# A change to a kernel

A Trainium2 kernel in Tile for eight cores. Each change is traced through the code before it is run; then its result is given, and at the end why.

## The inputs

From the reference program:

~~~python
kernel_name = 'mk_macaron_d1_jaxref_r8_033e99'
~~~

The reference program's inputs, by name, type and shape, before any split over the cores:

~~~text
L0_attn_x: bfloat16 [4, 1024, 128]
L0_attn_norm1_w: bfloat16 [128]
L0_attn_in_proj_w: bfloat16 [548, 128]
L0_attn_conv_w: bfloat16 [288, 4]
L0_attn_conv_b: bfloat16 [288]
L0_attn_A_log: bfloat16 [4, 16]
L0_attn_dt_bias: bfloat16 [4]
L0_attn_D: bfloat16 [4]
L0_attn_out_proj_w: bfloat16 [128, 256]
L0_attn_norm2_w: bfloat16 [128]
L0_attn_gate_w: bfloat16 [352, 128]
L0_attn_up_w: bfloat16 [352, 128]
L0_attn_down_w: bfloat16 [128, 352]
L0_ffn_sw1: bfloat16 [128, 256]
L0_ffn_sw2: bfloat16 [128, 256]
L0_ffn_sw3: bfloat16 [256, 128]
L0_ffn_ew1: bfloat16 [8, 128, 256]
L0_ffn_ew2: bfloat16 [8, 128, 256]
L0_ffn_ew3: bfloat16 [8, 256, 128]
L0_ffn_rw: bfloat16 [128, 8]
L0_ffn_rb: bfloat16 [8]
~~~

## The kernel

This version passes the check below.

~~~python
import numpy as np
import concourse.bass as bass
import concourse.tile as tile
from concourse import mybir
from contextlib import ExitStack
F32 = mybir.dt.float32
BF16 = mybir.dt.bfloat16
U8 = mybir.dt.uint8
AF = mybir.ActivationFunctionType
ALU = mybir.AluOpType
AX = mybir.AxisListType
GROUPS = [list(range(8))]
PI = float(np.pi)
TH_MAX = 190.0
MAGIC = 12582912.0
NH = 256
def input_shard_spec():
    return {"L0_attn_x": (("core_a", "core_b"), "hbm", None)}
def run(*gens):
    gens = list(gens)
    while gens:
        for g in list(gens):
            try:
                next(g)
            except StopIteration:
                gens.remove(g)
def kernel(tc, ins, outs):
    with ExitStack() as st:
        _body(tc, ins, outs, st)
def _body(tc, ins, outs, st):
    nc = tc.nc
    out = outs[0]
    I = {k.replace("L0_attn_", "").replace("L0_ffn_", ""): v[tuple([slice(None)] * len(v.shape))] for k, v in ins.items()}
    cp = st.enter_context(tc.sbuf_pool(name="const", bufs=1))
    wp = st.enter_context(tc.sbuf_pool(name="wts", bufs=1))
    sp = st.enter_context(tc.sbuf_pool(name="act", bufs=1))
    hp = st.enter_context(tc.sbuf_pool(name="hid", bufs=4))
    pp = st.enter_context(tc.psum_pool(name="ps", bufs=2))
    ve, se, ge, te = nc.vector, nc.scalar, nc.gpsimd, nc.tensor
    PB = {"g": 2, "G": 1, "acc": 1, "h1": 2, "h2": 2}
    def ps(tag, name, shape=(128, 512), dt=F32):
        return pp.tile(list(shape), dt, tag=tag, name=name, bufs=PB[tag])
    def S(name, shape, dt=F32):
        return sp.tile(list(shape), dt, name=name)
    def C(name, shape, dt=F32):
        return cp.tile(list(shape), dt, name=name)
    ET = mybir.EngineType
    st.enter_context(tc.manual_schedule(engines={ET.PE, ET.Activation, ET.DVE, ET.Pool}))
    se.preload_act_table_set("silu_and_others")
    wrm = C("wrm", (128, 512), BF16)
    ve.memset(wrm[:], 1.0)
    def warm(n, tag):
        wps = ps(tag, "wps")
        for _ in range(n):
            te.matmul(wps[:], lhsT=wrm[:, 0:128], rhs=wrm[:], start=True, stop=True)
    warm(4, "g")
    pid = ve.partition_id()
    prev = ve.snap((pid // 2) * 2)
    pidv = ve.snap(pid)
    dma = nc.sync.dma_start
    x_sb = [S(f"x_sb{h}", (128, 2, 128), BF16) for h in range(2)]
    xview = I["x"][0].rearrange("(h p i) d -> h p i d", h=2, i=2)
    for h in range(2):
        dma(out=x_sb[h][:], in_=xview[h])
    rw_b = C("rw_b", (128, 8), BF16)
    dma(out=rw_b[:], in_=I["rw"])
    rb_b = C("rb_b", (128, 8), BF16)
    dma(out=rb_b[:], in_=I["rb"].partition_broadcast(128))
    ipw = I["in_proj_w"]
    cw_b = C("cw_b", (96, 3, 4), BF16)
    dma(out=cw_b[:], in_=I["conv_w"].rearrange("(j p) k -> p j k", p=96))
    wx = wp.tile([96, 3, 128], BF16, name="wx")
    dma(out=wx[:], in_=ipw[256:544, :].rearrange("(j p) d -> p j d", p=96))
    prm_b = C("prm_b", (128, 4), BF16)
    dma(out=prm_b[:, 0:1], in_=I["norm1_w"].unsqueeze(1))
    w1 = wp.tile([128, 9, 256], BF16, name="w1")
    w2 = wp.tile([128, 9, 256], BF16, name="w2")
    w3 = wp.tile([128, 9, 2, 128], BF16, name="w3")
    dma(out=w1[:, 0, :], in_=I["sw1"])
    dma(out=w2[:, 0, :], in_=I["sw2"])
    dma(out=w3[:, 0], in_=I["sw3"].rearrange("(j p) d -> p j d", p=128))
    def load_experts(a, b):
        dma(out=w1[:, 1 + a:1 + b, :], in_=I["ew1"][a:b].rearrange("e p h -> p e h"))
        dma(out=w2[:, 1 + a:1 + b, :], in_=I["ew2"][a:b].rearrange("e p h -> p e h"))
        dma(out=w3[:, 1 + a:1 + b].rearrange("p e j d -> p (e j) d"),
            in_=I["ew3"][a:b].rearrange("e (j p) d -> p (e j) d", p=128))
    load_experts(0, 2)
    load_experts(2, 5)
    load_experts(5, 8)
    cb = C("cb", (1, 288), BF16)
    dma(out=cb[:], in_=I["conv_b"].unsqueeze(0))
    wz = wp.tile([128, 2, 128], BF16, name="wz")
    dma(out=wz[:], in_=ipw[0:256, :].rearrange("(j p) d -> p j d", p=128))
    wd4 = C("wd4", (4, 129), BF16)
    dma(out=wd4[:, 0:128], in_=ipw[544:548, :])
    dma(out=wd4[:, 128:129], in_=I["dt_bias"].unsqueeze(1))
    al64 = C("al64", (64, 1), BF16)
    dma(out=al64[:], in_=I["A_log"].rearrange("h (n o) -> (h n) o", o=1))
    D_b = C("D_b", (128, 4), BF16)
    dma(out=D_b[:], in_=I["D"].partition_broadcast(128))
    dma(out=prm_b[:, 1:2], in_=I["norm2_w"].unsqueeze(1))
    gun = wp.tile([88, 2, 4, 128], BF16, name="gun")
    for q, nm in enumerate(("gate_w", "up_w")):
        dma(out=gun[:, q], in_=I[nm].rearrange("(j p) d -> p j d", p=88))
    dnn = wp.tile([128, 352], BF16, name="dnn")
    dma(out=dnn[:], in_=I["down_w"])
    won = wp.tile([128, 256], BF16, name="won")
    dma(out=won[:], in_=I["out_proj_w"])
    W = type("W", (), {})()
    ones = C("ones", (128, 128))
    ge.memset(ones[:], 1.0)
    mhalf = C("mhalf", (128, 8))
    ge.memset(mhalf[:], -0.5)
    phalf = C("phalf", (128, 8))
    ge.memset(phalf[:], 0.5)
    idf = C("idf", (128, 128))
    ge.affine_select(out=idf[:], in_=ones[:], compare_op=ALU.is_equal, fill=0.0, base=0,
                     pattern=[[-1, 128]], channel_multiplier=1)
    idb = C("idb", (128, 128), BF16)
    cmat = C("cmat", (128, 128))
    ge.tensor_scalar(out=cmat[:], in0=idf[:], scalar1=-1.0 / 128, scalar2=None, op0=ALU.add)
    rwf = C("rwf", (128, 8))
    rbf = C("rbf", (128, 8))
    def consts_a():
        W.hm = C("hm", (128, 4))
        ge.affine_select(out=W.hm[:], in_=ones[:, 0:4], compare_op=ALU.is_ge, fill=0.0, base=0,
                         pattern=[[-32, 4]], channel_multiplier=1)
        ge.affine_select(out=W.hm[:], in_=W.hm[:], compare_op=ALU.is_ge, fill=0.0, base=31,
                         pattern=[[32, 4]], channel_multiplier=-1)
        W.imr = C("imr", (128, 4))
        ge.affine_select(out=W.imr[:], in_=W.hm[:], compare_op=ALU.is_ge, fill=0.0, base=-16,
                         pattern=[[-32, 4]], channel_multiplier=1)
    def consts_b():
        zz = C("zz", (128, 64))
        ge.memset(zz[:], 0.0)
        zv = zz[:].rearrange("p (h n) -> p h n", h=4)
        W.Pm = C("Pm", (128, 4, 2, 16))
        ge.affine_select(out=W.Pm[:, :, 0, :], in_=zv, compare_op=ALU.not_equal, fill=1.0, base=-16,
                         pattern=[[-32, 4], [-1, 16]], channel_multiplier=1)
        ge.affine_select(out=W.Pm[:, :, 1, :], in_=zv, compare_op=ALU.not_equal, fill=-1.0, base=0,
                         pattern=[[-32, 4], [-1, 16]], channel_multiplier=1)
        W.Pb = C("Pb", (128, 128), BF16)
        W.Bm = C("Bm", (128, 4, 16))
        ge.affine_select(out=W.Bm[:], in_=zv, compare_op=ALU.not_equal, fill=1.0, base=-16,
                         pattern=[[-32, 4], [-1, 16]], channel_multiplier=1)
        ge.affine_select(out=W.Bm[:], in_=W.Bm[:], compare_op=ALU.not_equal, fill=1.0, base=0,
                         pattern=[[-32, 4], [-1, 16]], channel_multiplier=1)
        W.par = C("par", (128, 4, 2))
        ge.affine_select(out=W.par[:], in_=ones[:, 0:8].rearrange("p (a b) -> p a b", b=2), compare_op=ALU.not_equal,
                         fill=0.0, base=0, pattern=[[0, 4], [1, 2]], channel_multiplier=0)
        sel4f = C("sel4f", (4, 128))
        ge.affine_select(out=sel4f[:], in_=ones[0:4, :], compare_op=ALU.is_ge, fill=0.0, base=0,
                         pattern=[[1, 128]], channel_multiplier=-32)
        W.sel4 = C("sel4", (4, 128), BF16)
        ge.affine_select(out=W.sel4[:], in_=sel4f[:], compare_op=ALU.is_ge, fill=0.0, base=31,
                         pattern=[[-1, 128]], channel_multiplier=32)
        W.sel64 = C("sel64", (64, 4, 2, 16), BF16)
        W.one = C("oneN", (128, NH))
        W.hh = [S(f"hh{h}", (128, 2, 132)) for h in range(2)]
        W.LL = S("LL", (128, 513))
        W.X = S("X", (128, 513), BF16)
        W.onb = C("onb", (1, 128), BF16)
        W.sc = [S(f"sc{h}", (128, 2, 4, 4, 32), BF16) for h in range(2)]
    def consts_c():
        ge.memset(W.one[:], 1.0)
        ge.memset(W.LL[:, 0:1], 0.0)
        W.e11 = C("e11", (128, 1))
        ge.memset(W.e11[:], 1e-11)
        W.e5 = C("e5", (128, 1))
        ge.memset(W.e5[:], 1e-5)
        W.tiny = C("tiny", (128, 1))
        ge.memset(W.tiny[:], 1e-30)
        for h in range(2):
            ge.memset(W.hh[h][:, :, 128:129], float(np.sqrt(128e-6)))
        ge.memset(W.onb[:], 1.0)
        ge.tensor_copy(out=W.sel64[:], in_=idf[0:64, 0:64].rearrange("p (h o n) -> p h o n", h=4, o=1).to_broadcast([64, 4, 2, 16]))
    def consts_d():
        ve.tensor_copy(out=W.Pb[:], in_=W.Pm[:].rearrange("p h r n -> p (h r n)"))
        W.im1 = C("im1", (128, 1))
        ve.reduce_sum(out=W.im1[:], in_=W.imr[:], axis=AX.X)
        W.im4 = C("im4", (128, 1))
        ve.tensor_scalar(out=W.im4[:], in0=W.im1[:], scalar1=PI / 4, scalar2=None, op0=ALU.mult)
        ve.tensor_copy(out=W.X[:, 0:1], in_=W.im1[:])
        W.odd = C("odd", (128, 1))
        ve.tensor_copy(out=W.odd[:], in_=W.par[:].rearrange("p a b -> p (a b)")[:, bass.ds(pidv, 1)])
        W.hmo = C("hmo", (128, 4))
        ve.tensor_scalar(out=W.hmo[:], in0=W.hm[:], scalar1=W.odd[:], scalar2=None, op0=ALU.mult)
    def rpow(dst, src, tag, eps, mul=1.0):
        n = src.shape[-1]
        t = S(f"rp{tag}", (128, n))
        ve.tensor_scalar(out=t[:], in0=src, scalar1=mul, scalar2=eps, op0=ALU.mult, op1=ALU.add)
        ge.tensor_tensor(out=dst, in0=t[:], in1=mhalf[:, 0:n], op=ALU.pow)
    def stats(src, tag):
        mv = S(f"mv{tag}", (128, 2, 2))
        bs = S(f"bs{tag}", (128, 2, 6))
        for i in range(2):
            ve.bn_stats(out=bs[:, i, :], in_=src[:, i, :])
        for i in range(2):
            ve.bn_aggr(out=mv[:, i, :], in_=bs[:, i, :])
        return mv
    class Half:
        pass
    prw = ps("G", "prw", (128, 8))
    def front(src, tag, acc, pt="g", H=None):
        H = H or Half()
        H.acc, H.first = acc
        raw = src.dtype == F32
        pR = ps("g", "pR", (128, NH), F32 if raw else BF16)
        for i in range(2):
            te.transpose(pR[:, 128 * i:128 * i + 128], src[:, i, :], idf[:] if raw else idb[:])
        mv = stats(src, tag)
        rs = S(f"rs{tag}", (128, 2))
        rpow(rs[:], mv[:, :, 1], tag, 1e-5)
        yield H
        xTf = S(f"xTf{tag}", (128, NH))
        se.copy(out=xTf[:], in_=pR[:])
        yield
        pl = ps(pt, "pl", (128, 16))
        for i in range(2):
            te.matmul(pl[:, 8 * i:8 * i + 8], lhsT=xTf[:, 128 * i:128 * i + 128], rhs=W.rwc[:], start=True, stop=True)
        yield
        xn = S(f"xn{tag}", (128, 2, 128), BF16)
        for i in range(2):
            ve.tensor_scalar(out=xn[:, i, :], in0=src[:, i, :], scalar1=mv[:, i, 0:1],
                             scalar2=rs[:, i:i + 1], op0=ALU.subtract, op1=ALU.mult)
        yield
        lg = S(f"lg{tag}", (128, 2, 8))
        for i in range(2):
            ve.scalar_tensor_tensor(out=lg[:, i, :], in0=pl[:, 8 * i:8 * i + 8], scalar=rs[:, i:i + 1], in1=rbf[:], op0=ALU.mult, op1=ALU.add)
        pT = ps("g", "pT", (128, NH), BF16)
        for i in range(2):
            te.transpose(pT[:, 128 * i:128 * i + 128], xn[:, i, :], idb[:])
        yield
        m8 = S(f"m8{tag}", (128, 2, 8))
        ve.max(out=m8[:, 0, :], in_=lg[:, 0, :])
        H.xTb = S(f"xTb{tag}", (128, NH), BF16)
        ve.tensor_copy(out=H.xTb[:], in_=pT[:])
        ve.max(out=m8[:, 1, :], in_=lg[:, 1, :])
        nsm = S(f"sm{tag}", (128, 2, 1))
        ve.scalar_tensor_tensor(out=nsm[:], in0=m8[:, :, 0:1], scalar=-1.0, in1=m8[:, :, 1:2], op0=ALU.mult, op1=ALU.subtract)
        th = S(f"th{tag}", (128, 2, 8))
        mk = S(f"mk{tag}", (128, 2, 8))
        for i in range(2):
            ve.tensor_scalar(out=mk[:, i, :], in0=lg[:, i, :], scalar1=m8[:, i, 1:2], scalar2=0.5, op0=ALU.is_ge, op1=ALU.mult)
        yield
        for i in range(2):
            se.activation(out=th[:, i, :], in_=lg[:, i, :], func=AF.Tanh, scale=2.0, bias=nsm[:, i, :])
        H.gt = S(f"gt{tag}", (128, 2, 8), BF16)
        ve.scalar_tensor_tensor(out=H.gt[:], in0=th[:], scalar=1.0, in1=mk[:], op0=ALU.add, op1=ALU.mult)
        H.xg, H.s1, H.hb, H.p1 = {0: H.xTb}, {}, {}, {}
        yield
    def e_gate(H, e, eng=None):
        if e == 0:
            return
        G = ps("G", "G", (128, NH))
        for i in range(2):
            te.matmul(G[:, 128 * i:128 * i + 128], lhsT=H.gt[:, i, e - 1:e].to_broadcast([128, 128]),
                      rhs=idb[:], start=True, stop=True)
        Gs = hp.tile([128, NH], BF16, tag="Gs", name="Gs")
        se.copy(out=Gs[:], in_=G[:])
        xg = hp.tile([128, NH], BF16, tag="xg", name="xg")
        (eng or ge).tensor_tensor(out=xg[:], in0=H.xTb[:], in1=Gs[:], op=ALU.mult)
        H.xg[e] = xg
    def e_h1m(H, e):
        H.p1[e] = h1 = ps("h1", "h1", (128, 2, NH))
        for j in range(2):
            te.matmul(h1[:, j, :], lhsT=w1[:, e, 128 * j:128 * j + 128], rhs=H.xTb[:], start=True, stop=True)
    def e_h1s(H, e):
        s1 = hp.tile([128, 2, NH], BF16, tag="s1", name="s1")
        se.activation(out=s1[:], in_=H.p1.pop(e)[:], func=AF.Silu)
        H.s1[e] = s1
    def e_h1(H, e):
        e_h1m(H, e)
        e_h1s(H, e)
    def e_h2(H, e):
        h2 = ps("h2", "h2", (128, 2, NH))
        for j in range(2):
            te.matmul(h2[:, j, :], lhsT=w2[:, e, 128 * j:128 * j + 128], rhs=H.xg[e][:], start=True, stop=True)
        hb = hp.tile([128, 2, NH], BF16, tag="hb", name="hb")
        ve.tensor_tensor(out=hb[:], in0=h2[:], in1=H.s1[e][:], op=ALU.mult)
        H.hb[e] = hb
    def e_out(H, e):
        for j in range(2):
            for i in range(2):
                te.matmul(H.acc[:, i, :], lhsT=H.hb[e][:, j, 128 * i:128 * i + 128], rhs=w3[:, e, j, :],
                          start=(H.first and e == 0 and j == 0 and i == 0), stop=(e == 8 and j == 1), skip_group_check=True)
    def moe_steps(HA, HB):
        seq = [(HA, e) for e in range(9)] + [(HB, e) for e in range(9)]
        e_h1(HA, 0)
        e_h1m(HA, 1)
        e_h2(HA, 0)
        e_gate(HA, 1, ve)
        e_h1s(HA, 1)
        e_h1m(HA, 2)
        e_gate(HA, 2)
        yield 0
        e_h2(HA, 1)
        e_gate(HA, 3)
        e_h1s(HA, 2)
        e_out(HA, 0)
        e_gate(HA, 4)
        yield 1
        n = len(seq)
        for k in range(2, n + 2):
            if k + 3 < 9:
                e_gate(*seq[k + 3])
            if k + 1 < n:
                e_h1(*seq[k + 1])
            if k < n:
                e_h2(*seq[k])
            if k > 2:
                e_out(*seq[k - 2])
            if 10 <= k + 2 < n:
                e_gate(*seq[k + 2])
            yield k
    def prep():
        prm = C("prm", (128, 2))
        ge.tensor_copy(out=prm[:, 0:1], in_=prm_b[:, 0:1])
        n1, n2 = prm[:, 0:1], prm[:, 1:2]
        W.WU = wp.tile([128, 4, 288], BF16, name="WU")
        wxs = wp.tile([96, 4, 3, 128], BF16, name="wxs")
        for k in range(4):
            ge.tensor_tensor(out=wxs[:, k], in0=wx[:], in1=cw_b[:, :, k:k + 1].to_broadcast([96, 3, 128]), op=ALU.mult)
        yield
        for k in range(4):
            b = ps("g", "wu", (128, 288))
            for j in range(3):
                te.matmul(b[:, 96 * j:96 * j + 96], lhsT=wxs[:, k, j, :], rhs=idb[0:96, 0:96], start=True, stop=True)
            yield
            ve.tensor_scalar(out=W.WU[:, k, :], in0=b[:], scalar1=n1, scalar2=None, op0=ALU.mult)
        W.WZ = wp.tile([128, 384], BF16, name="WZ")
        b = ps("g", "wzp", (128, 386))
        for j in range(2):
            te.matmul(b[:, 128 * j:128 * j + 128], lhsT=wz[:, j, :], rhs=idb[:], start=True, stop=True)
        te.matmul(b[:, 256:384], lhsT=wd4[:, 0:128], rhs=W.sel4[:], start=True, stop=True)
        te.matmul(b[:, 384:385], lhsT=W.sel4[:], rhs=wd4[:, 128:129], start=True, stop=True)
        te.matmul(b[:, 385:386], lhsT=W.sel64[:].rearrange("p h r n -> p (h r n)"), rhs=al64[:], start=True, stop=True)
        yield
        se.mul(out=W.WZ[:], in_=b[:, 0:384], mul=n1)
        W.rowp = C("rowp", (128, 2))
        ve.tensor_copy(out=W.rowp[:], in_=b[:, 384:386])
        W.nA = C("nA", (128, 1))
        ve.tensor_scalar(out=W.nA[:], in0=W.rowp[:, 1:2], scalar1=-1.0, scalar2=None, op0=ALU.mult)
        W.DI = wp.tile([128, 4, 4, 32], BF16, name="DI")
        ge.tensor_scalar(out=prm[:, 1:2], in0=prm_b[:, 1:2], scalar1=float(np.sqrt(128.0)), scalar2=None, op0=ALU.mult)
        yield
        ge.tensor_tensor(out=W.DI[:], in0=idf[:].rearrange("p (b o t) -> p b o t", b=4, o=1).to_broadcast([128, 4, 4, 32]),
                         in1=D_b[:].rearrange("p (a h o) -> p a h o", a=1, o=1).to_broadcast([128, 4, 4, 32]), op=ALU.mult)
        W.n2 = n2
        yield
    def prep_o():
        W.WD = wp.tile([128, 3, 128], BF16, name="WD")
        W.WO = wp.tile([128, 2, 128], BF16, name="WO")
        b = ps("G", "wdo", (128, 640), BF16)
        for j in range(2):
            te.transpose(b[:, 128 * j:128 * j + 128], won[:, 128 * j:128 * j + 128], idb[:])
            te.transpose(b[:, 256 + 128 * j:256 + 128 * j + 128], dnn[:, 128 * j:128 * j + 128], idb[:])
        te.transpose(b[0:96, 512:640], dnn[:, 256:352], idb[:])
        yield
        se.copy(out=W.WO[:], in_=b[:, 0:256].rearrange("p (j d) -> p j d", j=2))
        se.copy(out=W.WD[:, 0:2, :], in_=b[:, 256:512].rearrange("p (j d) -> p j d", j=2))
        se.copy(out=W.WD[0:96, 2, :], in_=b[0:96, 512:640])
        yield
    W.WG = wp.tile([128, 2, 352], BF16, name="WG")
    def prep_g(q):
        b = ps("G", "wg", (128, 352))
        for j in range(4):
            te.matmul(b[:, 88 * j:88 * j + 88], lhsT=gun[:, q, j, :], rhs=idb[0:88, 0:88], start=True, stop=True)
        ve.tensor_scalar(out=W.WG[:, q, :], in0=b[:], scalar1=W.n2, scalar2=None, op0=ALU.mult)
    accT = ps("acc", "acc1", (128, 2, 2, 128))
    fa, fb_ = front(x_sb[0], "a0", (accT[:, 0], True), "h2"), front(x_sb[1], "a1", (accT[:, 1], False))
    pr = prep()
    ve.tensor_copy(out=idb[:], in_=idf[:])
    W.Kz = [S(f"Kz{h}", (128, 2, 640), BF16) for h in range(2)]
    se.mul(out=W.Kz[0][:].rearrange("p i x -> p (i x)"), in_=ones[:, 0:1].to_broadcast([128, 1280]), mul=0.0)
    consts_a()
    consts_b()
    HA = next(fa)
    W.rwc = C("rwc", (128, 8))
    ve.tensor_scalar(out=rwf[:], in0=rw_b[:], scalar1=0.5, scalar2=None, op0=ALU.mult)
    HB = next(fb_)
    warm(1, "h1")
    te.matmul(prw[:], lhsT=cmat[:], rhs=rwf[:], start=True, stop=True)
    ve.tensor_scalar(out=rbf[:], in0=rb_b[:], scalar1=0.5, scalar2=None, op0=ALU.mult)
    next(fa)
    next(fb_)
    se.copy(out=W.rwc[:], in_=prw[:])
    next(fa)
    next(fa)
    next(fa)
    next(fb_)
    for i in range(2):
        se.mul(out=W.Kz[1][:, i], in_=ones[:, 0:1].to_broadcast([128, 640]), mul=0.0)
    next(pr)
    run(fa)
    consts_c()
    x1 = [None, None]
    xl = [None, None]
    xrT = S("xrT", (128, 515), BF16)
    M = [Half(), Half()]
    def m1(h, acc):
        x1[h] = S(f"x1_{h}", (128, 2, 128))
        ve.scalar_tensor_tensor(out=x1[h][:], in0=acc[:], scalar=0.5, in1=x_sb[h][:], op0=ALU.mult, op1=ALU.add)
        mv = stats(x1[h], f"b{h}")
        rr = S(f"rr{h}", (128, 2))
        rl = S(f"rl{h}", (128, 2))
        def lin():
            xl[h] = S(f"xl{h}", (128, 2, 128))
            for i in range(2):
                ge.tensor_scalar(out=xl[h][:, i, :], in0=x1[h][:, i, :], scalar1=mv[:, i, 0:1],
                                 scalar2=rl[:, i:i + 1], op0=ALU.subtract, op1=ALU.mult)
        if h == 0:
            rpow(rr[:], mv[:, :, 1], f"b2{h}", 1e-11, 1.0 + 1e-6)
        else:
            se.activation(out=rr[:], in_=mv[:, :, 1], func=AF.Ln, scale=1.0 + 1e-6, bias=W.e11[:])
            se.activation(out=rl[:], in_=mv[:, :, 1], func=AF.Ln, bias=W.e5[:])
            se.activation(out=rr[:], in_=rr[:], func=AF.Exp, scale=-0.5)
            se.activation(out=rl[:], in_=rl[:], func=AF.Exp, scale=-0.5)
            lin()
        yield
        xr = S(f"xr{h}", (128, 2, 128), BF16)
        pT = ps("g", "pTb", (128, NH), BF16)
        for i in range(2):
            ve.tensor_scalar(out=xr[:, i, :], in0=x1[h][:, i, :], scalar1=mv[:, i, 0:1],
                             scalar2=rr[:, i:i + 1], op0=ALU.subtract, op1=ALU.mult)
        yield
        for i in range(2):
            te.transpose(pT[:, 128 * i:128 * i + 128], xr[:, i, :], idb[:])
        yield
        if h == 1:
            M[h].hsend = S("hsend", (128, 4), BF16)
            ve.tensor_copy(out=M[h].hsend[:].rearrange("c (p i) -> c i p", i=2), in_=pT[:].rearrange("c (i p) -> c i p", i=2)[:, :, 126:128])
        ve.tensor_copy(out=xrT[:, 3 + NH * h:3 + NH * h + NH].rearrange("c (p i) -> c i p", i=2), in_=pT[:].rearrange("c (i p) -> c i p", i=2))
        yield
        if h == 0:
            rpow(rl[:], mv[:, :, 1], f"b1{h}", 1e-5)
            lin()
        yield
    ubc = [S(f"ubc{h}", (128, 2, 288), BF16) for h in range(2)]
    def p_b(tag):
        pu = ps(tag, "pu", (128, 288))
        te.matmul(pu[:], lhsT=W.onb[:], rhs=cb[:], start=True, stop=False)
        return pu
    def p_u(h, i, pu):
        for k in range(4):
            c0 = 128 * (2 * h + i) + k
            te.matmul(pu[:], lhsT=xrT[:, c0:c0 + 128], rhs=W.WU[:, k, :], start=False, stop=(k == 3))
    def m_z(h, tag="h2"):
        m = M[h]
        pz = ps(tag, "pz", (128, 2, NH))
        for j in range(2):
            te.matmul(pz[:, j, :], lhsT=W.WZ[:, 128 * j:128 * j + 128], rhs=xrT[:, 3 + NH * h:3 + NH * h + NH], start=True, stop=True)
        m.sz = S(f"sz{h}", (128, 2, NH), BF16)
        se.activation(out=m.sz[:], in_=pz[:], func=AF.Silu)
    pdt = [None, None]
    ev = [S(f"ev{h}", (128, NH)) for h in range(2)]
    def m_dt(h):
        pdt[h] = ps("g", "pdt", (128, NH))
        te.matmul(pdt[h][:], lhsT=W.WZ[:, 256:384], rhs=xrT[:, 3 + NH * h:3 + NH * h + NH], start=True, stop=True)
        ve.tensor_scalar(out=ev[h][:], in0=pdt[h][:], scalar1=W.rowp[:, 0:1], scalar2=40.0, op0=ALU.add, op1=ALU.min)
    bcx = S("bcx", (128, 4, 32))
    bc1 = S("bc1", (128, 32))
    def after_a():
        g = m1(0, HA.acc)
        next(g)
        yield
        yield
        next(g)
        yield
        next(g)
        yield
        next(g)
        yield
        m_dt(0)
        yield
        run(g)
        yield
    ag = after_a()
    for k in moe_steps(HA, HB):
        if k == 0:
            consts_d()
        if k >= 1:
            next(fb_, None)
        if k >= 4:
            next(pr, None)
        if k >= 10:
            next(ag, None)
    run(ag)
    run(pr)
    mx = m1(1, HB.acc)
    LL, X = W.LL, W.X
    tht = [S(f"tht{h}", (128, NH)) for h in range(2)]
    l1 = [S(f"l1{h}", (128, NH)) for h in range(2)]
    tau = [S(f"tau{h}", (128, NH)) for h in range(2)]
    ph = [S(f"ph{h}", (128, NH)) for h in range(2)]
    kk = [S(f"kk{h}", (128, NH)) for h in range(2)]
    eQ = [S(f"eQ{h}", (128, NH), BF16) for h in range(2)]
    eK = [S(f"eK{h}", (128, NH), BF16) for h in range(2)]
    dQ = [S(f"dQ{h}", (128, 8, 32)) for h in range(2)]
    dK = [S(f"dK{h}", (128, 8, 32)) for h in range(2)]
    mid = S("mid", (128, 16, 1))
    sA = C("sA", (128, 1))
    if True:
        se.preload_act_table_set("natural_log_exp_and_others")
        se.activation(out=sA[:], in_=W.rowp[:, 1:2], func=AF.Exp, scale=0.5)
        def dt_a(h):
            se.activation(out=ev[h][:], in_=ev[h][:], func=AF.Exp)
            se.activation(out=ev[h][:], in_=ev[h][:], func=AF.Ln, bias=1.0)
        def dt_t(h):
            ve.scalar_tensor_tensor(out=tht[h][:], in0=pdt[h][:], scalar=W.rowp[:, 0:1], in1=ev[h][:], op0=ALU.add, op1=ALU.max)
            ve.tensor_scalar(out=tht[h][:], in0=tht[h][:], scalar1=sA[:], scalar2=TH_MAX, op0=ALU.mult, op1=ALU.min)
        def dt_b(h):
            se.activation(out=l1[h][:], in_=tht[h][:], func=AF.Square)
            se.activation(out=l1[h][:], in_=l1[h][:], func=AF.Ln, bias=1.0)
        def dt_s(h):
            o = NH * h
            ve.tensor_tensor_scan(out=LL[:, 1 + o:1 + o + NH], data0=W.one[:], data1=l1[h][:],
                                  initial=(0.0 if h == 0 else LL[:, o:o + 1]), op0=ALU.mult, op1=ALU.add)
            LLv = LL[:, 1 + o:1 + o + NH].rearrange("p (c t) -> p c t", t=32)
            LLe = LL[:, o:o + NH].rearrange("p (c t) -> p c t", t=32)
            yield
            mv_ = LLv[:, :, 15:16].to_broadcast([128, 8, 32])
            ve.tensor_tensor(out=dQ[h][:], in0=LLv, in1=mv_, op=ALU.subtract)
            ge.tensor_tensor(out=dK[h][:], in0=LLe, in1=mv_, op=ALU.subtract)
            yield
            ve.tensor_copy(out=mid[:, 8 * h:8 * h + 8], in_=LLv[:, :, 15:16])
            yield
        def dt_k(h):
            ge.tensor_tensor(out=eK[h][:], in0=eK[h][:], in1=tht[h][:], op=ALU.mult)
        def dt_q(h):
            se.activation(out=eQ[h][:], in_=dQ[h][:].rearrange("p c t -> p (c t)"), func=AF.Exp, scale=-0.5)
        def dt_x(h):
            se.activation(out=eK[h][:], in_=dK[h][:].rearrange("p c t -> p (c t)"), func=AF.Exp, scale=0.5, bias=W.nA[:])
        dt_a(0)
        next(mx)
        pus = {ti: p_b("h1" if ti > 1 else "h2") for ti in (1, 2, 3, 0)}
        p_u(0, 1, pus[1])
        po_ = prep_o()
        next(po_)
        dt_t(0)
        next(mx)
        run(po_)
        dt_b(0)
        next(mx)
        warm(3, "G")
        next(mx)
        m_dt(1)
        hall = S("hall", (128, 8, 4), BF16)
        with tc.collective(replica_groups=GROUPS, shared_outs=[hall[:]], sems=1) as cc:
            (recv,) = cc.sems
            inc = cc.remote_dma_broadcast_einops(hall[:], M[1].hsend[:], remote_sem=recv, repeat="R p f -> S p R f")
            cc.wait_inc(recv, inc, acquire=[hall[:]])
        s0, s1_ = dt_s(0), dt_s(1)
        for ti in (2, 3):
            p_u(1, ti - 2, pus[ti])
        next(s0)
        dt_a(1)
        next(s0)
        dt_t(1)
        run(s0)
        ve.tensor_scalar(out=xrT[:, 0:3], in0=hall[:].rearrange("p r f -> p (r f)")[:, bass.ds(prev * 4 + 1, 3)],
                         scalar1=W.odd[:], scalar2=None, op0=ALU.mult)
        p_u(0, 0, pus[0])
        warm(12, "G")
        ebx = S("ebx", (128, 4, 32))
        slot = {1: 0, 2: 1, 3: 2, 0: 3}
        def bc_e(tis):
            for ti in tis:
                se.activation(out=ebx[:, slot[ti], :], in_=pus[ti][:, 256:288], func=AF.Exp, scale=-1.0)
        bcv = bcx[:].rearrange("p i (r n) -> p i r n", r=2)
        sq = S("sq", (128, 4, 2, 16))
        ss = S("ss", (128, 8))
        ea = S("ea", (128, 16))
        em = S("em", (128, 16, 1))
        fE = S("fE", (128, 16, 1))
        da = S("da", (128, 16))
        hL = S("hL", (128, 1))
        def bc_l(a, b):
            se.activation(out=ebx[:, a:b], in_=ebx[:, a:b], func=AF.Ln, bias=1.0)
        def bc_x(a, b):
            se.activation(out=ebx[:, a:b], in_=ebx[:, a:b], func=AF.Exp, scale=-1.0)
        def bc_v(tis):
            for ti in tis:
                ve.tensor_tensor(out=bcx[:, ti, :], in0=pus[ti][:, 256:288], in1=ebx[:, slot[ti], :], op=ALU.mult)
            a, b = tis[0], tis[-1] + 1
            ve.tensor_tensor(out=sq[:, a:b], in0=bcv[:, a:b], in1=bcv[:, a:b], op=ALU.mult)
            ve.tensor_reduce(out=ss[:].rearrange("p (i r) -> p i r", i=4)[:, a:b], in_=sq[:, a:b], axis=AX.X, op=ALU.add)
        bc_e((1, 2, 3))
        bc_l(0, 3)
        bc_x(0, 3)
        bc_v((1, 2, 3))
        dt_b(1)
        next(s1_)
        bc_e((0,))
        dt_q(0)
        bc_l(3, 4)
        dt_x(0)
        bc_x(3, 4)
        next(s1_)
        run(s1_)
        dt_k(0)
        ve.tensor_scalar(out=hL[:], in0=LL[:, 512:513], scalar1=-0.5, scalar2=None, op0=ALU.mult)
        bc_v((0,))
        ve.tensor_tensor(out=da[:, 0:15], in0=mid[:, 1:16, 0], in1=mid[:, 0:15, 0], op=ALU.subtract)
        ve.tensor_tensor(out=da[:, 15:16], in0=LL[:, 512:513], in1=mid[:, 15:16, 0], op=ALU.subtract)
        prep_g(0)
        dt_q(1)
        dt_x(1)
        dt_k(1)
        se.activation(out=ss[:], in_=ss[:], func=AF.Ln, bias=W.tiny[:])
        se.activation(out=em[:], in_=mid[:], func=AF.Exp, scale=-0.5)
        se.activation(out=ss[:], in_=ss[:], func=AF.Exp, scale=0.5)
        se.activation(out=fE[:], in_=mid[:], func=AF.Exp, scale=0.5, bias=hL[:])
        se.activation(out=ea[:], in_=da[:], func=AF.Exp, scale=-0.5)
        ve.tensor_scalar(out=ss[:], in0=ss[:], scalar1=1e-6, scalar2=None, op0=ALU.add)
        ve.reciprocal(out=ss[:], in_=ss[:])
        bcn = S("bcn", (128, 4, 2, 16), BF16)
        ve.tensor_tensor(out=bcn[:], in0=bcv, in1=ss[:].rearrange("p (i r o) -> p i r o", r=2, o=1).to_broadcast([128, 4, 2, 16]), op=ALU.mult)
        bcr = S("bcr", (128, 2, 4, 8, 16), BF16)
        for r in range(2):
            ve.tensor_copy(out=bcr[:, r], in_=bcn[:, :, r, :].unsqueeze(2).to_broadcast([128, 4, 8, 16]))
        prep_g(1)
        pbc = [None, None]
        for h in range(2):
            pbc[h] = ps("g", "pbc", (128, 2, NH))
            for r in range(2):
                for i in range(2):
                    te.matmul(pbc[h][:, r, 128 * i:128 * i + 128], lhsT=bcr[:, r, 2 * h + i].rearrange("p a b -> p (a b)"), rhs=idb[:], start=True, stop=True)
        se.preload_act_table_set("sigmoid_and_others")
        for h in range(2):
            se.activation(out=ev[h][:], in_=l1[h][:], func=AF.Sigmoid, scale=-0.5)
        warm(9, "G")
        BT = [S(f"BT{h}", (128, NH), BF16) for h in range(2)]
        BE = [S(f"BE{h}", (128, NH), BF16) for h in range(2)]
        CT = [S(f"CT{h}", (128, NH), BF16) for h in range(2)]
        Qbd = [S(f"Qbd{h}", (128, 4, NH), BF16) for h in range(2)]
        Kd = [S(f"Kd{h}", (128, NH), BF16) for h in range(2)]
        QF = [S(f"QF{h}", (128, 8, 32), BF16) for h in range(2)]
        ki = [S(f"ki{h}", (128, NH), mybir.dt.int32) for h in range(2)]
        def b_t(h):
            ve.tensor_tensor(out=BT[h][:], in0=pbc[h][:, 0], in1=eK[h][:], op=ALU.mult)
            ge.tensor_tensor(out=BE[h][:].rearrange("p (c t) -> p c t", t=32), in0=BT[h][:].rearrange("p (c t) -> p c t", t=32),
                             in1=fE[:, 8 * h:8 * h + 8].to_broadcast([128, 8, 32]), op=ALU.mult)
        def p_s(h):
            ve.tensor_tensor_scan(out=ph[h][:], data0=W.one[:], data1=tau[h][:],
                                  initial=(W.im4[:] if h == 0 else ph[0][:, NH - 1:NH]), op0=ALU.mult, op1=ALU.add)
        def p_i(h):
            ve.tensor_scalar(out=ki[h][:], in0=ph[h][:], scalar1=1.0 / PI, scalar2=None, op0=ALU.mult)
        def p_k(h):
            ve.scalar_tensor_tensor(out=kk[h][:], in0=ph[h][:], scalar=1.0 / PI, in1=ki[h][:], op0=ALU.mult, op1=ALU.subtract)
        for h in range(2):
            ve.tensor_tensor(out=tau[h][:], in0=tht[h][:], in1=ev[h][:], op=ALU.mult)
            se.activation(out=tau[h][:], in_=tau[h][:], func=AF.Arctan)
        se.preload_act_table_set("silu_and_others")
        b_t(0)
        p_s(0)
        b_t(1)
        p_i(0)
        p_s(1)
        p_k(0)
        p_i(1)
        for h in range(1):
            ve.tensor_tensor(out=CT[h][:], in0=pbc[h][:, 1], in1=eQ[h][:], op=ALU.mult)
        p_k(1)
        for h in range(1, 2):
            ve.tensor_tensor(out=CT[h][:], in0=pbc[h][:, 1], in1=eQ[h][:], op=ALU.mult)
        abig = [S(f"abig{h}", (128, 64, 8)) for h in range(2)]
        for h in range(2):
            ge.memset(abig[h][:, :, 7:8], 0.0)
            ge.tensor_copy(out=abig[h][:, :, 0:7], in_=ea[:, 8 * h:8 * h + 7].unsqueeze(1).to_broadcast([128, 64, 7]))
        KT = [S(f"KT{h}", (128, 4, 2, 128), BF16) for h in range(2)]
        KE = [S(f"KE{h}", (128, NH), BF16) for h in range(2)]
        KET = [S(f"KET{h}", (128, 2, 128), BF16) for h in range(2)]
        Hst = [S(f"Hst{h}", (128, 64, 8), BF16) for h in range(2)]
        tE = [S(f"tE{h}", (128, 64)) for h in range(2)]
        pI, pK = [None, None], [None, None]
        px = [None, None]
        def k_a(h):
            o = NH * h
            se.activation(out=X[:, 1 + o:1 + o + NH], in_=kk[h][:], func=AF.Sin, scale=2.0 * PI * 0.9999998)
            px[h] = ps(("G", "acc")[h], "px", (128, 2 * NH))[:, 0:NH] if h == 0 else ps("acc", "px", (128, 2 * NH))
            te.matmul(px[h][:, 0:NH], lhsT=W.Pb[:], rhs=X[:, o:o + NH], start=True, stop=True)
            ve.tensor_tensor(out=KE[h][:], in0=px[h][:, 0:NH], in1=BE[h][:], op=ALU.mult)
        def k_d(h):
            ve.tensor_tensor(out=Kd[h][:], in0=px[h][:, 0:NH], in1=BT[h][:], op=ALU.mult)
        def fill(n):
            for _ in range(n):
                te.matmul(px[1][:, NH:2 * NH], lhsT=wrm[:, 0:128], rhs=wrm[:, 0:NH], start=True, stop=True)
        def k_t(h, j, src):
            if j:
                pK[h] = ps(("h2", "h1")[h], "pK", (128, 2, NH), BF16)
            for i in range(2):
                te.transpose(pK[h][:, j, 128 * i:128 * i + 128], src[:, 128 * i:128 * i + 128], idb[:])
        def k_b(h):
            se.copy(out=KET[h][:].rearrange("p i r -> p (i r)"), in_=pK[h][:, 1])
        def k_m(h, eng, bs):
            for b in bs:
                o = KT[h][:, b].rearrange("p i r -> p (i r)")
                if eng is se:
                    se.mul(out=o, in_=pK[h][:, 0], mul=W.hm[:, b:b + 1])
                else:
                    ve.tensor_scalar(out=o, in0=pK[h][:, 0], scalar1=W.hm[:, b:b + 1], scalar2=None, op0=ALU.mult)
        def k_c(h):
            pI[h] = ps(("h2", "acc")[h], "pI", (128, 64, 8))
            for i in range(2):
                for b in range(4):
                    for hd in range(4):
                        te.matmul(pI[h][32 * hd:32 * hd + 32, :, 4 * i + b], lhsT=KT[h][:, b, i, 32 * hd:32 * hd + 32],
                                  rhs=ubc[h][:, i, 64 * hd:64 * hd + 64], start=True, stop=True, skip_group_check=True)
        def k_z(h):
            for i in range(2):
                ge.tensor_copy(out=W.Kz[h][:, i].rearrange("p (b x) -> p b x", x=160)[:, :, 0:32],
                               in_=Kd[h][:, 128 * i:128 * i + 128].rearrange("p (b t) -> p b t", b=4))
        def q_a(h, eng):
            o = NH * h
            eng.tensor_tensor(out=CT[h][:], in0=CT[h][:], in1=X[:, 1 + o:1 + o + NH], op=ALU.mult)
        def q_b(h, hds, eng):
            for hd in hds:
                if eng is se:
                    se.mul(out=Qbd[h][:, hd, :], in_=CT[h][:], mul=W.hm[:, hd:hd + 1])
                else:
                    eng.tensor_scalar(out=Qbd[h][:, hd, :], in0=CT[h][:], scalar1=W.hm[:, hd:hd + 1], scalar2=None, op0=ALU.mult)
        def q_f(h):
            ge.tensor_tensor(out=QF[h][:], in0=CT[h][:].rearrange("p (c t) -> p c t", t=32),
                             in1=em[:, 8 * h:8 * h + 8].to_broadcast([128, 8, 32]), op=ALU.mult)
        def scan(h):
            ve.tensor_tensor_scan(out=Hst[h][:].rearrange("p d c -> p (d c)"), data0=pI[h][:].rearrange("p d c -> p (d c)"),
                                  data1=abig[h][:].rearrange("p d c -> p (d c)"), initial=0.0, op0=ALU.add, op1=ALU.mult)
        psc = {}
        def s_a(h, i):
            psc[h, i] = p = ps(("g", "h1")[h], "psc", (128, 4, 4, 32))
            te.matmul(p[:].rearrange("p b h t -> p (b h t)"), lhsT=idb[:], rhs=W.DI[:].rearrange("p b h t -> p (b h t)"), start=True, stop=False,
                      skip_group_check=True)
            for b in range(4):
                t0 = 128 * i + 32 * b
                te.matmul(p[:, b], lhsT=W.Kz[h][:, i, 128 * b:128 * b + 128], rhs=Qbd[h][:, :, t0:t0 + 32], start=False, stop=(b == 3), skip_group_check=True)
        def s_c(h, i):
            ge.affine_select(out=W.sc[h][:, i], in_=W.sc[h][:, i], compare_op=ALU.is_ge, fill=0.0,
                             base=0, pattern=[[32, 4], [0, 4], [1, 32]], channel_multiplier=-1)
        def s_b(h, i):
            se.copy(out=W.sc[h][:, i].rearrange("p b h t -> p (b h t)"), in_=psc[h, i][:].rearrange("p b h t -> p (b h t)"))
            s_c(h, i)
        po = [None, None]
        def o_st(h):
            po[h] = ps(("G", "h2")[h], "po", (128, 2, NH))
            c0 = max(1, 8 * h)
            for c in range(c0, 8 * h + 8):
                t0 = 32 * (c - 8 * h)
                for q in range(2):
                    te.matmul(po[h][64 * q:64 * q + 64, :, t0:t0 + 32], lhsT=Hst[(c - 1) // 8][:, :, (c - 1) % 8],
                              rhs=Qbd[h][:, q:4:2, t0:t0 + 32], start=(c == c0), stop=False, skip_group_check=True)
        def o_loc(h, i):
            for hd in range(4):
                g, q = divmod(hd, 2)
                te.matmul(po[h][64 * q:64 * q + 64, g, 128 * i:128 * i + 128], lhsT=ubc[h][:, i, 64 * hd:64 * hd + 64],
                          rhs=W.sc[h][:, i, :, hd, :], start=False, stop=False, skip_group_check=True)
        for h, i, ti in ((0, 0, 0), (1, 0, 2), (1, 1, 3)):
            se.activation(out=ubc[h][:, i, :], in_=pus[ti][:], func=AF.Silu)
        k_a(0)
        k_d(0)
        k_a(1)
        k_d(1)
        se.activation(out=ubc[0][:, 1, :], in_=pus[1][:], func=AF.Silu)
        xe = S("xe", (128, 2))
        pe_ = ps("h1", "pe_", (128, 1))
        te.matmul(pe_[:], lhsT=W.Pb[:], rhs=X[:, 512:513], start=True, stop=True)
        se.copy(out=xe[:, 1:2], in_=X[:, 512:513])
        se.copy(out=xe[:, 0:1], in_=pe_[:])
        k_t(0, 1, KE[0])
        k_t(0, 0, Kd[0])
        k_b(0)
        k_t(1, 1, KE[1])
        k_b(1)
        Rt = S("Rt", (128, 4, 2, 16), BF16)
        for r in range(2):
            ge.tensor_scalar(out=Rt[:, :, r, :], in0=W.Bm[:], scalar1=xe[:, r:r + 1], scalar2=None, op0=ALU.mult)
        k_z(0)
        pE = ps("h1", "pE", (128, 64))
        for hd in range(4):
            for h in range(2):
                for i in range(2):
                    te.matmul(pE[32 * hd:32 * hd + 32, :], lhsT=KET[h][:, i, 32 * hd:32 * hd + 32], rhs=ubc[h][:, i, 64 * hd:64 * hd + 64],
                              start=(h == 0 and i == 0), stop=(h == 1 and i == 1), skip_group_check=True)
        Es = S("Es", (128, 64), BF16)
        se.copy(out=Es[:], in_=pE[:])
        q_a(0, ve)
        k_m(0, ve, range(4))
        fill(2)
        pR = ps("G", "pR", (128, 64))
        te.matmul(pR[:], lhsT=Rt[:].rearrange("p h r n -> p (h r n)"), rhs=Es[:], start=True, stop=True)
        k_t(1, 0, Kd[1])
        ssend = S("ssend", (128, 64), BF16)
        se.copy(out=ssend[:], in_=pR[:])
        sall = S("sall", (128, 8, 64), BF16)
        with tc.collective(replica_groups=GROUPS, shared_outs=[sall[:]], sems=1) as cc:
            (recv,) = cc.sems
            inc = cc.remote_dma_broadcast_einops(sall[:], ssend[:], remote_sem=recv, repeat="R p f -> S p R f")
            cc.wait_inc(recv, inc, acquire=[sall[:]])
        k_z(1)
        k_m(1, se, (0, 1))
        fill(2)
        q_b(0, range(4), ve)
        q_f(0)
        k_c(0)
        s_a(0, 0)
        scan(0)
        s_b(0, 0)
        s_a(0, 1)
        s_b(0, 1)
        q_a(1, ge)
        m_z(0, "h1")
        ve.tensor_tensor(out=tE[0][:], in0=Hst[0][:, :, 6], in1=pI[0][:, :, 7], op=ALU.add)
        sin_ = S("sin_", (128, 4, 64), BF16)
        sv = S("sv", (128, 1, 64), BF16)
        ve.tensor_copy(out=sv[:, 0, :], in_=sall[:].rearrange("p r f -> p (r f)")[:, bass.ds(prev * 64, 64)])
        ve.tensor_tensor(out=sin_[:], in0=sv[:].to_broadcast([128, 4, 64]), in1=W.hmo[:].unsqueeze(2).to_broadcast([128, 4, 64]), op=ALU.mult)
        o_st(0)
        for i in range(2):
            o_loc(0, i)
        k_m(1, se, (2, 3))
    accT = ps("acc", "acc2", (128, 2, 2, 128))
    def chain(h):
        m = M[h]
        for g in range(2):
            te.matmul(po[h][:, g, :], lhsT=sin_[:, 2 * g:2 * g + 2, :].rearrange("p a b -> p (a b)"), rhs=QF[h][:].rearrange("p c t -> p (c t)"),
                      start=False, stop=True, skip_group_check=True)
        gz = S(f"gz{h}", (128, 2, NH), BF16)
        ve.tensor_tensor(out=gz[:], in0=po[h][:], in1=m.sz[:], op=ALU.mult)
        yield
        pho = ps("g", "pho", (128, 2, 128))
        for g in range(2):
            for i in range(2):
                te.matmul(pho[:, i, :], lhsT=gz[:, g, i:NH:2], rhs=W.WO[:, g, :],
                          start=(i == 0 and g == 0), stop=(i == 1 and g == 1), skip_group_check=True)
        hh = W.hh[h]
        ve.tensor_tensor(out=hh[:, :, 0:128], in0=pho[:], in1=xl[h][:], op=ALU.add)
        yield
        hss = S(f"hss{h}", (128, 2))
        hsq = S(f"hsq{h}", (128, 2, 132))
        for i in range(2):
            se.activation(out=hsq[:, i, 0:129], in_=hh[:, i, 0:129], func=AF.Square, accum_out=hss[:, i:i + 1])
        rh = S(f"rh{h}", (128, 2))
        ge.tensor_tensor(out=rh[:], in0=hss[:], in1=mhalf[:, 0:2], op=ALU.pow)
        yield
        hn = S(f"hn{h}", (128, 2, 128), BF16)
        pT2 = ps("g", "pT2", (128, NH), BF16)
        for i in range(2):
            ve.tensor_scalar(out=hn[:, i, :], in0=hh[:, i, 0:128], scalar1=rh[:, i:i + 1], scalar2=None, op0=ALU.mult)
            te.transpose(pT2[:, 128 * i:128 * i + 128], hn[:, i, :], idb[:])
        xh = S(f"xh{h}", (128, 2, 128))
        ge.tensor_tensor(out=xh[:], in0=x1[h][:], in1=hh[:, :, 0:128], op=ALU.add)
        yield
        hnT = S(f"hnT{h}", (128, NH), BF16)
        ve.tensor_copy(out=hnT[:], in_=pT2[:])
        yield
        fs = S(f"fs{h}", (128, 3, NH), BF16)
        fbb = S(f"fbb{h}", (128, 3, NH), BF16)
        pups = []
        for j0, nj, n in ((0, 2, 128), (2, 1, 96)):
            pg = ps("h1", "pg", (128, nj, NH))
            pu = ps("h2", "pup", (128, nj, NH))
            for j in range(nj):
                c0 = 128 * (j0 + j)
                te.matmul(pg[0:n, j, :], lhsT=W.WG[:, 0, c0:c0 + n], rhs=hnT[:], start=True, stop=True)
            se.activation(out=fs[0:n, j0:j0 + nj, :], in_=pg[0:n], func=AF.Silu)
            for j in range(nj):
                c0 = 128 * (j0 + j)
                te.matmul(pu[0:n, j, :], lhsT=W.WG[:, 1, c0:c0 + n], rhs=hnT[:], start=True, stop=True)
            pups.append(pu)
        yield
        for (j0, nj, n), pu in zip(((0, 2, 128), (2, 1, 96)), pups):
            ve.tensor_tensor(out=fbb[0:n, j0:j0 + nj, :], in0=pu[0:n], in1=fs[0:n, j0:j0 + nj, :], op=ALU.mult)
        yield
        pd = ps("g", "pd", (128, 2, 128))
        for j in range(3):
            for i in range(2):
                n = 128 if j < 2 else 96
                te.matmul(pd[:, i, :], lhsT=fbb[0:n, j, 128 * i:128 * i + 128], rhs=W.WD[0:n, j, :],
                          start=(i == 0 and j == 0), stop=(i == 1 and j == 2), skip_group_check=True)
        m.x2 = S(f"x2{h}", (128, 2, 128))
        ve.tensor_tensor(out=m.x2[:], in0=pd[:], in1=xh[:], op=ALU.add)
        yield
        f = front(m.x2, f"c{h}", (accT[:, h], h == 0), H=m.H)
        next(f)
        yield
        for _ in f:
            yield
    ca, cb_ = chain(0), chain(1)
    for h in range(2):
        M[h].H = Half()
    def adv(g, n=1):
        for _ in range(n):
            next(g, None)
    adv(ca)
    q_b(1, (2, 3), ve)
    k_c(1)
    m_z(1, "g")
    q_f(1)
    adv(ca)
    q_b(1, (0, 1), ve)
    ve.scalar_tensor_tensor(out=pI[1][:, :, 0], in0=tE[0][:], scalar=ea[:, 7:8], in1=pI[1][:, :, 0], op0=ALU.mult, op1=ALU.add)
    scan(1)
    ve.tensor_scalar(out=Hst[0][:, :, 7], in0=tE[0][:], scalar1=ea[:, 7:8], scalar2=None, op0=ALU.mult)
    s_a(1, 0)
    s_a(1, 1)
    adv(ca)
    s_b(1, 0)
    s_b(1, 1)
    o_st(1)
    o_loc(1, 0)
    adv(ca)
    o_loc(1, 1)
    adv(ca)
    adv(cb_)
    adv(ca, 2)
    adv(cb_)
    adv(ca)
    warm(3, "G")
    adv(cb_)
    adv(ca)
    warm(3, "G")
    adv(cb_)
    adv(ca)
    adv(cb_)
    adv(ca, 3)
    adv(cb_)
    adv(ca)
    adv(cb_)
    adv(ca)
    HA, HB = M[0].H, M[1].H
    ov = out.rearrange("b (s h p i) d -> h p (b s) (i d)", s=2, h=2, p=128)
    def final(h, acc):
        fin = S(f"fin{h}", (128, 2, 128), BF16)
        ve.scalar_tensor_tensor(out=fin[:], in0=acc[:], scalar=0.5, in1=M[h].x2[:], op0=ALU.mult, op1=ALU.add)
        fall = [S(f"fall{h}{j}", (64, 8, 256), BF16) for j in range(2)]
        with tc.collective(replica_groups=GROUPS, shared_outs=[f[:] for f in fall], sems=2) as cc:
            inc = [cc.remote_dma_broadcast_einops(fall[j][:], fin[64 * j:64 * j + 64].rearrange("p i d -> p (i d)"), remote_sem=cc.sems[j],
                                                  repeat="R p f -> S p R f") for j in range(2)]
            for j in range(2):
                cc.wait_inc(cc.sems[j], inc[j], acquire=[fall[j][:]])
        for j in range(2):
            dma(out=ov[h][64 * j:64 * j + 64], in_=fall[j][:])
    for k in moe_steps(HA, HB):
        adv(cb_, 2 if k == 3 else 1)
        if k == 10:
            final(0, HA.acc)
    final(1, HB.acc)
~~~

## The check

Each version is built for the chip and then run in the instruction-level simulator with its race detector on. The run must end, and the outputs must be finite and agree with the reference within bounds. A version can fail by a data race, a semaphore race, a deadlock, NaN or inf, wrong values, a read of memory that it has not written, or a refusal by the build. The simulator fills memory that was never written with NaN and refuses most reads of bytes that still belong to an earlier tile. Tile gives a tile its slot at its first write; tiles of one tag take their slots in the order in which the code first writes them, while other ready work may be reordered; a deadlock over slots is found when the kernel is built.

## Change 1, to the kernel above

~~~diff
--- before.py
+++ after.py
@@ -284,34 +284,36 @@
             for i in range(2):
                 te.matmul(H.acc[:, i, :], lhsT=H.hb[e][:, j, 128 * i:128 * i + 128], rhs=w3[:, e, j, :],
                           start=(H.first and e == 0 and j == 0 and i == 0), stop=(e == 8 and j == 1), skip_group_check=True)
-    def moe_steps(HA, HB):
+    def moe_steps(HA, HB, late=False):
         seq = [(HA, e) for e in range(9)] + [(HB, e) for e in range(9)]
+        n = len(seq)
+        gates = {1: (3,), 2: (4,), 3: (5, 6)}
+        for i in range(7, n):
+            if i != 9:
+                k = 8 if late and i == 10 else i - 3
+                gates[k] = gates.get(k, ()) + (i,)
         e_h1(HA, 0)
         e_h1m(HA, 1)
         e_h2(HA, 0)
         e_gate(HA, 1, ve)
         e_h1s(HA, 1)
         e_h1m(HA, 2)
-        e_gate(HA, 2)
+        e_gate(HA, 2, ve)
         yield 0
-        e_h2(HA, 1)
-        e_gate(HA, 3)
-        e_h1s(HA, 2)
-        e_out(HA, 0)
-        e_gate(HA, 4)
-        yield 1
-        n = len(seq)
-        for k in range(2, n + 2):
-            if k + 3 < 9:
-                e_gate(*seq[k + 3])
-            if k + 1 < n:
-                e_h1(*seq[k + 1])
-            if k < n:
-                e_h2(*seq[k])
-            if k > 2:
-                e_out(*seq[k - 2])
-            if 10 <= k + 2 < n:
-                e_gate(*seq[k + 2])
+        for k in range(1, n + 2):
+            if k == 1:
+                e_h2(HA, 1)
+                e_h1s(HA, 2)
+                e_out(HA, 0)
+            else:
+                if k + 1 < n:
+                    e_h1(*seq[k + 1])
+                if k < n:
+                    e_h2(*seq[k])
+                if k > 2:
+                    e_out(*seq[k - 2])
+            for i in sorted(gates.get(k, ())):
+                e_gate(*seq[i], ve if late and i == 10 else None)
             yield k
     def prep():
         prm = C("prm", (128, 2))
@@ -445,13 +447,13 @@
         for k in range(4):
             c0 = 128 * (2 * h + i) + k
             te.matmul(pu[:], lhsT=xrT[:, c0:c0 + 128], rhs=W.WU[:, k, :], start=False, stop=(k == 3))
-    def m_z(h, tag="h2"):
-        m = M[h]
-        pz = ps(tag, "pz", (128, 2, NH))
+    def m_zm(h, tag):
+        M[h].pz = pz = ps(tag, "pz", (128, 2, NH))
         for j in range(2):
             te.matmul(pz[:, j, :], lhsT=W.WZ[:, 128 * j:128 * j + 128], rhs=xrT[:, 3 + NH * h:3 + NH * h + NH], start=True, stop=True)
-        m.sz = S(f"sz{h}", (128, 2, NH), BF16)
-        se.activation(out=m.sz[:], in_=pz[:], func=AF.Silu)
+    def m_zs(h):
+        M[h].sz = S(f"sz{h}", (128, 2, NH), BF16)
+        se.activation(out=M[h].sz[:], in_=M[h].pz[:], func=AF.Silu)
     pdt = [None, None]
     ev = [S(f"ev{h}", (128, NH)) for h in range(2)]
     def m_dt(h):
@@ -561,7 +563,7 @@
         ve.tensor_scalar(out=xrT[:, 0:3], in0=hall[:].rearrange("p r f -> p (r f)")[:, bass.ds(prev * 4 + 1, 3)],
                          scalar1=W.odd[:], scalar2=None, op0=ALU.mult)
         p_u(0, 0, pus[0])
-        warm(12, "G")
+        warm(7, "G")
         ebx = S("ebx", (128, 4, 32))
         slot = {1: 0, 2: 1, 3: 2, 0: 3}
         def bc_e(tis):
@@ -785,7 +787,7 @@
         se.copy(out=Es[:], in_=pE[:])
         q_a(0, ve)
         k_m(0, ve, range(4))
-        fill(2)
+        fill(3)
         pR = ps("G", "pR", (128, 64))
         te.matmul(pR[:], lhsT=Rt[:].rearrange("p h r n -> p (h r n)"), rhs=Es[:], start=True, stop=True)
         k_t(1, 0, Kd[1])
@@ -797,27 +799,30 @@
             inc = cc.remote_dma_broadcast_einops(sall[:], ssend[:], remote_sem=recv, repeat="R p f -> S p R f")
             cc.wait_inc(recv, inc, acquire=[sall[:]])
         k_z(1)
-        k_m(1, se, (0, 1))
+        k_m(1, se, range(4))
+        m_zm(0, "h1")
         fill(2)
         q_b(0, range(4), ve)
         q_f(0)
+        q_a(1, ge)
         k_c(0)
         s_a(0, 0)
         scan(0)
         s_b(0, 0)
         s_a(0, 1)
         s_b(0, 1)
-        q_a(1, ge)
-        m_z(0, "h1")
+        m_zs(0)
+        k_c(1)
         ve.tensor_tensor(out=tE[0][:], in0=Hst[0][:, :, 6], in1=pI[0][:, :, 7], op=ALU.add)
         sin_ = S("sin_", (128, 4, 64), BF16)
         sv = S("sv", (128, 1, 64), BF16)
         ve.tensor_copy(out=sv[:, 0, :], in_=sall[:].rearrange("p r f -> p (r f)")[:, bass.ds(prev * 64, 64)])
         ve.tensor_tensor(out=sin_[:], in0=sv[:].to_broadcast([128, 4, 64]), in1=W.hmo[:].unsqueeze(2).to_broadcast([128, 4, 64]), op=ALU.mult)
+        ve.scalar_tensor_tensor(out=pI[1][:, :, 0], in0=tE[0][:], scalar=ea[:, 7:8], in1=pI[1][:, :, 0], op0=ALU.mult, op1=ALU.add)
+        scan(1)
         o_st(0)
         for i in range(2):
             o_loc(0, i)
-        k_m(1, se, (2, 3))
     accT = ps("acc", "acc2", (128, 2, 2, 128))
     def chain(h):
         m = M[h]
@@ -893,26 +898,25 @@
             next(g, None)
     adv(ca)
     q_b(1, (2, 3), ve)
-    k_c(1)
-    m_z(1, "g")
+    m_zm(1, "g")
+    m_zs(1)
     q_f(1)
     adv(ca)
     q_b(1, (0, 1), ve)
-    ve.scalar_tensor_tensor(out=pI[1][:, :, 0], in0=tE[0][:], scalar=ea[:, 7:8], in1=pI[1][:, :, 0], op0=ALU.mult, op1=ALU.add)
-    scan(1)
     ve.tensor_scalar(out=Hst[0][:, :, 7], in0=tE[0][:], scalar1=ea[:, 7:8], scalar2=None, op0=ALU.mult)
     s_a(1, 0)
     s_a(1, 1)
     adv(ca)
+    warm(4, "G")
     s_b(1, 0)
     s_b(1, 1)
+    adv(ca)
+    adv(ca)
+    adv(ca)
     o_st(1)
     o_loc(1, 0)
-    adv(ca)
     o_loc(1, 1)
     adv(ca)
-    adv(cb_)
-    adv(ca, 2)
     adv(cb_)
     adv(ca)
     warm(3, "G")
@@ -921,12 +925,13 @@
     warm(3, "G")
     adv(cb_)
     adv(ca)
+    adv(ca)
+    adv(ca)
     adv(cb_)
-    adv(ca, 3)
+    adv(ca)
+    adv(ca)
+    adv(ca)
     adv(cb_)
-    adv(ca)
-    adv(cb_)
-    adv(ca)
     HA, HB = M[0].H, M[1].H
     ov = out.rearrange("b (s h p i) d -> h p (b s) (i d)", s=2, h=2, p=128)
     def final(h, acc):
@@ -940,8 +945,8 @@
                 cc.wait_inc(cc.sems[j], inc[j], acquire=[fall[j][:]])
         for j in range(2):
             dma(out=ov[h][64 * j:64 * j + 64], in_=fall[j][:])
-    for k in moe_steps(HA, HB):
-        adv(cb_, 2 if k == 3 else 1)
+    for k in moe_steps(HA, HB, True):
+        adv(cb_, 0 if k == 0 else 2 if k in (1, 3, 4) else 1)
         if k == 10:
             final(0, HA.acc)
     final(1, HB.acc)
~~~

### Trace

1. Hunks in order.
- `moe_steps`: gains `late`, a `gates` table, and gate 2 on DVE. It touches tag G (1 bank) and the hp tags Gs and xg (4 slots each).
- `m_z` is split into `m_zm` (PE) and `m_zs` (ACT), with the tag now required.
- `warm(12)` becomes `warm(7)` on G, and the `fill(2)` before `pR` becomes `fill(3)` on `px[1]`.
- Middle: `k_m(1, se, range(4))`, then `m_zm(0, "h1")`. `q_a(1, ge)` moves up. `k_c(1)`, the carry into `pI[1]` and `scan(1)` move ahead of `o_st(0)`.
- Tail: `m_zm(1,"g")` and `warm(4,"G")` appear, and three `adv(ca)` now precede `o_st(1)`. The later advances are regrouped.
- Final loop: `late=True`, with new `cb_` counts.

2. Gate table. n=18, so `gates` is {1:(3), 2:(4), 3:(5,6), 4:(7), 5:(8), 7:(10), 8:(11), …, 14:(17)}; with `late`, entry 8 holds 10 and 11. Is any gate missing or late? Gates 1 and 2 are in the preamble, and 0 and 9 have e==0, where `H.xg` is preset to `{0: H.xTb}`. Gate i runs at trip i-3 or i-2, and `e_h2(seq[i])` runs at trip i. Every read of `H.xg[e]` follows its write.

3. Do the xg slots overflow? Trip 1 ends with 2,3 live; trip 2 with 3,4; trip 3 with 4,5,6; trip 4 with 5,6,7; trip 7 with 8,10; late trip 8 with 10,11; middle trip 12 with 13,14,15. At most three of four are held. G has one bank, and each gate's `se.copy` directly follows its matmuls, so trip 3's two gates pass through it in turn.

4. Does `e_out` keep its sequence? Trip 1 does `e_out(HA,0)`, trip 2 none, trip 3 does index 1, and trip 19 does index 17. HA's expert 8 falls at k=10, where `final(0)` reads its accumulator. Only HA's first matmul carries `start`. HB's first lands on cleared bits in disjoint columns, which the Trainium skill's PSUM page allows.

5. DVE gates: `xg` multiplies `H.xTb` by `Gs`, both bf16 in SBUF and both starting at partition 0. The operands are legal for DVE.

6. Is HB's gating ready in the first loop? `fb_` has given three of its seven yields before it. Trips 1 to 4 give the rest, so `gt` exists after k=4 and gate 10 at k=7 follows it.

7. Final loop. `chain` yields 8 times before `front`, then 7 more: 15 in all. Advances of `ca` before the loop are 1, 2, 3, then 4, 5, 6, then 7, 8, 9, then 10 to 12, then 13 to 15. HA therefore has `xTb`, `gt` and `xg` when the loop starts. `cb_` has five advances before the loop. Then k=0 adds 0, k=1 gives 6 and 7, k=2 gives 8, k=3 gives 9 and 10, k=4 gives 11 and 12, k=5 gives 13, k=6 gives 14, k=7 gives 15. HB's `e_h1(HB,0)` comes in trip k=8, after `xTb` (yield 14). Gates 10 and 11, also in k=8, follow `gt` (yield 15). The late flag and the counts agree.

8. Half 1's moved front part. `k_c(1)` needs all four blocks of `KT[1]`, and the four ACT multiplies now come before it. It needs `ubc[1]`, activated earlier. It writes `pI[1]` in tag acc (one bank), whose previous tenant is `px[1]`. The last accesses of `px[1]` are `k_d(1)` on DVE and `fill(2)` on PE, both earlier in code. The tile acc2 is first written by `e_out` in the final loop, after `scan(1)` has read `pI[1]`. The acc order holds.

9. Carry. `tE[0]` is written from `Hst[0][:, :, 6]` and `pI[0][:, :, 7]`. The DVE then adds `ea*tE[0]` into `pI[1][:, :, 0]` and runs `scan(1)`. The formula and order are unchanged. `Hst[0][:, :, 7]` is written later; does `o_st(0)` want it? That call reads columns 0 to 6 only. `o_st(1)` begins at c=8 and reads column 7, after its write. Each DVE operation takes at most one tensor from PSUM.

10. Tag h1 (2 banks): `pus[2]`, `pus[3]`, `pe_`, `pK[1]`, `pE`, then `pz` from `m_zm(0)`, then the two `psc(1,i)`. `pE` is freed by the `Es` copy and `pK[1]` by the four ACT multiplies, neither of which waits for `m_zm(0)` or anything after it on PE. `m_zs(0)` frees `pz` ahead of `s_a(1,*)`. `xrT`'s half-0 columns and `W.WZ` have long been written, and the halo columns 0:3 are not read here.

11. `q_a(1, ge)` on Pool reads `CT[1]` and `X`, both SBUF and finished by then. `q_b(1,…)` and `q_f(1)` read `CT[1]` afterwards.

12. Tag G: `pR`, then `po[0]`, then `warm(4,"G")`. Chain step 1 issues the `gz` read of `po[0]` before that warm. The extra `fill` writes columns 256:512 of `px[1]`, which nobody reads.

13. Tag h2 in the tail. Step 6 of `ca` writes two `pup` tiles, filling both banks after `pI[0]` is released by the `tE[0]` read. `o_st(1)` then wants a bank for `po[1]` while the reads of `pup` are in step 7, later in code. Does this close a cycle? PE would wait at `o_st(1)` for the DVE product `fbb`. That product needs the `pup` matmuls, earlier on PE, and `fs` on ACT, which needs `pg`, also earlier. ACT's preceding `s_b(1,*)` need `s_a(1,*)`, earlier on PE as well. DVE's preceding work (`hnT`, `hn`, `Hst[0]`, `q_b`) needs nothing from `o_st(1)`. The engines have separate queues, so DVE reaches `fbb` and frees the first bank: a stall, with no loop.

14. After that, `gz` of `cb_` step 1 reads `po[1]`, following `o_loc(1,0)`, `o_loc(1,1)` and the closing state matmul. `M[1].sz` was set by `m_zs(1)`. Half 1's own `pup` tiles come at k=1 and are read by `fbb` in the second advance of the same trip, before trip 2's `e_h2`.

15. Tag g (2 banks): `psc(0,0)`, `psc(0,1)`, `pz(1)`, `pho`, `pT2`, `pd`, half 1's `pho`, `pR`, `pl`, half 1's `pT2` (cb 4), then `pT` (ca 13). At `pT`, `pl` and half 1's `pT2` hold the banks. Step 13's `lg` reads `pl` on DVE before the transposes, with no need of `pT`, so a bank frees. `hnT` frees the other at cb 5.

16. Weighing: no read precedes its writer under the new order, and no added operand breaks an engine rule. The riskiest access is the first write of `po[1]` behind two live `pup` tiles. It is closed by `ve.tensor_tensor(out=fbb…)`, whose inputs all precede `o_st(1)` on PE. The forecast is a pass, with a slot deadlock at build as the residual risk.

Verdict before the run: it passes the check (chance of passing: 82 in 100).

### Result

The version passed the check.

## Why change 1 passed

A near version deadlocked:

~~~text
concourse.bass_interp.DeadlockException: Deadlock detected!
Tile h2_1471 (needed by I-1472, InstMatmult from kernel.py::278) is waiting for a slot of tag 'h2' (without tag= or offset=, a tile's tag is its name) of pool 'ps' (bufs=2); all of that tag's slots are held by pup_1460, pup_1467.
If the tiles on a line above must be live at the same time, raise bufs= for their tag or give some of them another tag.
Core 0, ins I-1473, InstMatmult from kernel.py::278 deadlocked waiting for instruction I-1472, InstMatmult from kernel.py::278 to start in instruction I-1473
[cut]
~~~

From that version to this one:

~~~diff
--- before.py
+++ after.py
@@ -947,5 +947,5 @@
             dma(out=ov[h][64 * j:64 * j + 64], in_=fall[j][:])
     for k in moe_steps(HA, HB, True):
-        adv(cb_, 2 if k in (2, 3) else 1)
+        adv(cb_, 0 if k == 0 else 2 if k in (1, 3, 4) else 1)
         if k == 10:
             final(0, HA.acc)
~~~

The place most likely to break is tag `h2`, two banks, where `chain(1)` and `e_h2` meet in the final loop. Sixth advance of `cb_`: both `pup` tiles are written. Seventh: `ve.tensor_tensor(out=fbb…)` reads them. Five advances precede the loop, so `adv(cb_, 0 if k == 0 else 2 if k in (1, 3, 4) else 1)` makes none at k=0 and the sixth and seventh together at k=1. `fbb` is therefore on the DVE queue before trip 2's `e_h2`.

The near version differs only in that line. Its `2 if k in (2, 3) else 1` made the sixth advance at k=0 and the seventh after trip 1's body. That body's `e_h2(HA, 1)` wanted a bank while both belonged to `pup_1460` and `pup_1467`. Its `hb` product stands ahead of `fbb` on DVE, whose order `tc.manual_schedule` takes from the code. So `hb` waited for the matmul, the matmul for a slot, and the slot for `fbb` behind `hb`. The message gives the tag, holders and waiting matmul; that it is expert 1 is likely, read from the counts.

The message gives one half of the deciding rule: both slots of `h2` are held, so the new tile must wait; it never gets one when the read that would free a slot stands behind the new tile's own consumer on the same in-order engine. The kernel before change 1 made seven `cb_` advances before the loop, so `fbb` preceded every `e_h2` there.

On a chip. No chip run of this version is shown, and a pass in the simulator leaves that open.

The trace in hindsight. The forecast was right. Step 14 decided it: both `pup` tiles of half 1 come at k=1 and are read "in the second advance of the same trip, before trip 2's `e_h2`". It rests on step 7's counts, which recount to five advances before the loop, then 6 and 7 at k=1. Step 16 named `po[1]` behind two live `pup` tiles as the riskiest access; the near run shows the tighter spot was half 1's `pup` pair against `e_h2`, already closed in step 14. The pass settles the residual slot-deadlock doubt for the build. No step rested on left-out lines.

To carry over. When generator advances are moved across a loop that allocates from the same PSUM tag, count the advances trip by trip. Check that the step reading the held tiles is issued before the next allocation of that tag whose own consumer sits ahead of that reader on the same in-order engine.
